# A change to a kernel

A Trainium2 kernel in raw Bass. Each change is traced through the code before it is run; then its result is given, and at the end why.

## The inputs

The reference program's inputs, by name, type and shape:

~~~text
x: float32 [2048, 256]
adj: int32 [2048, 2048]
L0_gnn_w_self: float32 [256, 256]
L0_gnn_w_neigh: float32 [256, 256]
L0_ffn_ln1_g: float32 [256]
L0_ffn_ln1_b: float32 [256]
L0_ffn_Wq: float32 [256, 256]
L0_ffn_bq: float32 [256]
L0_ffn_Wk: float32 [256, 256]
L0_ffn_bk: float32 [256]
L0_ffn_Wv: float32 [256, 256]
L0_ffn_bv: float32 [256]
L0_ffn_Wo: float32 [256, 256]
L0_ffn_bo: float32 [256]
L0_ffn_gate_W: float32 [256, 8]
L0_ffn_gate_b: float32 [8]
L0_ffn_W1: float32 [8, 256, 1024]
L0_ffn_b1: float32 [8, 1024]
L0_ffn_W2: float32 [8, 1024, 256]
L0_ffn_b2: float32 [8, 256]
~~~

## The kernel

This version passes the check below. Parts that the changes do not touch are left out, as marked.

~~~python
import concourse.bass as bass
from concourse import mybir
from contextlib import ExitStack
F32 = mybir.dt.float32
F16 = mybir.dt.float16
I32 = mybir.dt.int32
U32 = mybir.dt.uint32
ALU = mybir.AluOpType
ACT = mybir.ActivationFunctionType
AX = mybir.AxisListType
P = 128
N = 2048
D = 256
H = 8
HD = D // H
E = 8
FF = 4 * D
NT = N // P
KC = D // P
FC = FF // P
GT = 4
NG = NT // GT
GW = GT * P
SLOTS = (N + E * (P - 1)) // P
# ... lines 25 to 27 left out
SCALE = float(HD) ** -0.5
# ... lines 29 to 31 left out
KG = P // HD
class Link:
    def __init__(self, eng, sem):
        self.eng, self.sem, self.base, self.n, self.most = eng, sem, 0, 0, 0
# ... lines 36 to 52 left out
def phase_project(nc, T, dr):
    with ExitStack() as ctx:
        def sb(name, shape, dt=F32):
            return ctx.enter_context(nc.sbuf_tensor(name, shape, dt))
        def ps(name):
            return ctx.enter_context(nc.psum_tensor(name, [P, 512], F32))
        def sem(name):
            return ctx.enter_context(nc.semaphore(name))
        ident, v_all = T["ident"], T["v_all"]
        x_all = sb("x_all", [P, NT, D])
        adj_b = sb("adj_b", [P, GT, N], I32)
        xn0 = sb("xn0", [P, N])
        junk_v = sb("junk_v", [P, N])
        junk_a = sb("junk_a", [P, N])
# ... lines 67 to 85 left out
        xn2_t = sb("xn2_t", [P, KC, GW])
        qk32 = sb("qk32", [P, 2, GW])
        qk16 = sb("qk16", [P, 2, 2, GW], F16)
# ... lines 89 to 94 left out
        x_in, w_in, b_in = sem("x_in"), sem("w_in"), sem("b_in")
# ... lines 96 to 109 left out
        block = ctx.enter_context(nc.Block())
# ... lines 111 to 115 left out
        def _(sp):
            sp.dma_start(x_all[:, :, :], dr["x"].rearrange("(t p) d -> p t d", p=P)).then_inc(x_in, 16)
            for j in range(GT):
                sp.dma_start(adj_b[:, j, :], dr["adj"][j * P:(j + 1) * P, :]).then_inc(adj_in[j], 16)
                if j == 0:
                    for w, src in ((ws, "w_self"), (wn, "w_neigh"), (wq, "Wq"), (wk, "Wk"), (wv, "Wv")):
                        sp.dma_start(w[:, :, :], dr[src].rearrange("(c p) d -> p c d", p=P)).then_inc(w_in, 16)
                    for n, src in enumerate(("bq", "bk")):
                        sp.dma_start(bqk[:, n, :], dr[src].rearrange("(c p) -> p c", p=P),
                                     allow_slow_non_contiguous=True).then_inc(b_in, 16)
            def store_tile(g, j):
                rows = bass.ds(g * GW + j * P, P)
                sp.wait_ge(x1_ready, g * GT + (j + 1))
                sp.dma_start(dr["x1"][rows, :], x1_b[:, j % 2, :]).then_inc(tile_stored[j % 2], 16)
                sp.wait_ge(xn2_ready, g * GT + (j + 1))
                sp.dma_start(dr["xn2"][rows, :], xn2_b[:, j % 2, :]).then_inc(tile_stored[j % 2], 16)
            def store_group(g):
                cols = bass.ds(g * GW if isinstance(g, int) else sp.snap(g * GW), GW)
                for c in range(2 * KC):
                    sp.wait_ge(qk_split, g * (2 * KC) + (c + 1))
                    dst = dr["qh"] if c < KC else dr["kh"]
# ... lines 137 to 139 left out
            with sp.Fori(1, NG) as g:
                for j in range(GT):
                    sp.wait_ge(adj_summed, g * GT + (j - GT + 1))
                    sp.wait_ge(adj_counted, g * GT + (j - GT + 1))
                    sp.dma_start(adj_b[:, j, :], dr["adj"][bass.ds(g * GW + j * P, P), :]).then_inc(adj_in[j], 16)
# ... lines 145 to 183 left out
        def _(dve):
            link = Link(dve, dve_chain)
            dve.wait_ge(x_in, 16)
            with dve.Fori(0, NT) as t:
                nc.vector.bn_stats(stats[:, bass.ds(t, 1), :].rearrange("p a s -> p (a s)"),
                                   x_all[:, bass.ds(t, 1), :].rearrange("p a d -> p (a d)")).then_inc(dve_chain, 1)
# ... lines 190 to 205 left out
            dve.wait_ge(w_in, 16 * N_WEIGHTS)
# ... lines 207 to 211 left out
            def second(g, j):
                par = slice(j % 2, j % 2 + 1)
# ... lines 214 to 218 left out
            def body(g):
                for j in range(GT):
                    link.at(START if first(g, j) else g * (GT * PER) + (START + j * PER - 1))
                    one = bass.ds(g * GT + j, 1)
# ... lines 223 to 258 left out
        def _(pe):
            pe.wait_ge(consts, 3)
            pe.wait_ge(w_in, 16 * N_WEIGHTS)
            for kc in range(KC):
                for dc in range(KC):
                    last = nc.tensor.transpose(ps_x[:, kc * D + dc * P:kc * D + (dc + 1) * P],
                                               ws[:, dc, kc * P:(kc + 1) * P], ident[:, :])
# ... lines 266 to 273 left out
            def body(g):
                for j in range(GT):
# ... lines 276 to 278 left out
                    for kc in range(KC):
                        last = nc.tensor.transpose(ps_t1[:, kc * P:(kc + 1) * P], xn_b[:, j % 2, kc * P:(kc + 1) * P],
# ... lines 281 to 284 left out
                    for kc in range(KC):
                        last = nc.tensor.matmul(ps_g[j % 2][:, 0:D], xnt_b[:, j % 2, kc, :], ws_t[:, kc, :],
                                                start=kc == 0, stop=kc == KC - 1)
# ... lines 288 to 292 left out
            def second(g, j):
# ... lines 294 to 296 left out
                for kc in range(KC):
                    last = nc.tensor.transpose(ps_t2[:, kc * P:(kc + 1) * P], xn2_b[:, j % 2, kc * P:(kc + 1) * P],
# ... lines 299 to 302 left out
                for kc in range(KC):
                    last = nc.tensor.matmul(ps_v[:, 0:D], xn2_t[:, kc, j % GT * P:(j % GT + 1) * P], wv[:, kc, :],
                                            start=kc == 0, stop=kc == KC - 1)
                last.then_inc(v_done, 1)
            def queries_keys(g):
                for c in range(2 * KC):
                    w = wq if c < KC else wk
                    wait(pe, qk_hi, g * (2 * KC) + (c - 1))
                    for kc in range(KC):
                        last = nc.tensor.matmul(ps_q[c % 2][:, :], w[:, kc, (c % KC) * P:(c % KC + 1) * P],
                                                xn2_t[:, kc, :], start=kc == 0, stop=kc == KC - 1)
# ... lines 314 to 318 left out
        def _(act):
            act.wait_ge(spread, 1)
            nc.scalar.activation(ws_t[:, :, :].rearrange("p a b -> p (a b)"), ps_x[:, :], ACT.Copy).then_inc(spread_out, 1)
            for g, bank in enumerate((ps_t1, ps_t2, ps_g[0], ps_g[1])):
                act.wait_ge(spread, g + 2)
                nc.scalar.activation(xn0[:, g * GW:(g + 1) * GW], bank[:, :], ACT.Copy).then_inc(spread_out, 1)
# ... lines 325 to 343 left out
            def second(g, j):
# ... lines 345 to 352 left out
                nc.scalar.activation(v_all[:, bass.ds(g * GT + j, 1), :, :].rearrange("p a h d -> p (a h) d"),
                                     ps_v[:, 0:D].rearrange("p (h d) -> p h d", h=H), ACT.Copy).then_inc(v_out, 1)
# ... lines 355 to 366 left out
def phase_attend(nc, T, dr):
    UNITS, LAST = H * NG, H * NG - 1
    QW = 3 * HD
# ... lines 370 to 372 left out
    with ExitStack() as ctx:
        def sb(name, shape, dt=F32):
            return ctx.enter_context(nc.sbuf_tensor(name, shape, dt))
        def sem(name):
            return ctx.enter_context(nc.semaphore(name))
        ident, v_all = T["ident"], T["v_all"]
        q_st = sb("q_st", [P, NG, GW], F16)
        k_st = sb("k_st", [P, 2, N], F16)
        p_ring = sb("p_ring", [P, PR, GW])
        stage = sb("stage", [P, 2, FF])
        max_part = sb("max_part", [P, PIECES])
        max_col = sb("max_col", [P, GT])
        max_row = sb("max_row", [GT, 2, P], F16)
        v_head = sb("v_head", [P, 2, NT, HD])
        ones = sb("ones_b", [P, HD])
        add_up = sb("add_up", [P, HD])
        o_raw, d_raw = sb("o_raw", [P, GW]), sb("d_raw", [P, GW])
        inv, o_unit = sb("inv", [P, P]), sb("o_unit", [P, P])
        ps_m = [ctx.enter_context(nc.psum_tensor(f"ps_m{n}", [P, 512], F32)) for n in range(2)]
        ps_e = [ctx.enter_context(nc.psum_tensor(f"ps_e{n}", [P, 512], F32)) for n in range(2)]
        ps_o = ctx.enter_context(nc.psum_tensor("ps_o", [P, 512], F32))
        ps_d = ctx.enter_context(nc.psum_tensor("ps_d", [P, 512], F32))
        ps_s = ctx.enter_context(nc.psum_tensor("ps_s", [P, 512], F32))
        ps_r = ctx.enter_context(nc.psum_tensor("ps_r", [P, 512], F32))
        q_in = [sem(f"q_in{c}") for c in range(NG)]
        row_in = [sem(f"row_in{c}") for c in range(NG)]
        k_in, k_const = sem("k_in"), sem("k_const")
        piece_done, piece_max = sem("piece_done"), [sem(f"piece_max{n}") for n in range(2)]
        max_ready, max_turned, row_ready = sem("max_ready"), sem("max_turned"), sem("row_ready")
        scores_done, probs_ready = sem("scores_done"), sem("probs_ready")
# ... lines 403 to 409 stand in the diff
        def ge(eng, s, b, n, per, extra):
            if isinstance(b, int):
                if per * (4 * b + n) + extra > 0:
                    eng.wait_ge(s, per * (4 * b + n) + extra)
            else:
                eng.wait_ge(s, b * (4 * per) + (per * n + extra))
        def head_ge(eng, s, b, n, per, extra=0):
            eng.wait_ge(s, (b + n // NG + 1) * per + extra if isinstance(b, int) else b * per + (per * (n // NG + 1) + extra))
        def over_units(eng, step):
            step(0, 0)
            with eng.Fori(0, H - 1) as b:
                for n in range(1, NG + 1):
                    step(b, n)
            for n in range(1, NG):
                step(H - 1, n)
        def exists(b, n):
            return not isinstance(b, int) or NG * b + n < UNITS
# ... lines 427 to 431 left out
        def _(sp):
            def load_q(b, n):
                c, head = n % NG, b + n // NG
                for part, row in ((0, 0), (1, HD), (0, 2 * HD)):
                    sp.dma_start(q_st[row:row + HD, c, :],
                                 dr["qh"][part, bass.ds(head * HD, HD), c * GW:(c + 1) * GW]).then_inc(q_in[c], 16)
            def load_k(head, parity):
                for part, row in ((0, 0), (0, HD), (1, 2 * HD)):
                    sp.dma_start(k_st[row:row + HD, parity, :],
                                 dr["kh"][part, bass.ds(head * HD, HD), :]).then_inc(k_in, 16)
            def store_row(b, n):
                c = n % NG
                for part in range(2):
                    sp.dma_start(q_st[QW + part:QW + part + 1, c, :], max_row[:, part, :]).then_inc(row_in[c], 16)
# ... lines 446 to 453 stand in the diff
                    load_q(b, n + 3)
                if n == 1 and exists(b, NG):
                    load_k(b + 1, bass.ds((b + 1) % 2, 1))
                if exists(b, n + 1):
                    ge(sp, row_ready, b, n, 1, 2)
# ... lines 459 to 481 stand in the diff
            pool.wait_ge(k_const, 1)
            nc.gpsimd.memset(ones[:, :], 1.0).then_inc(ones_ready, 1)
            pool.wait_ge(ones_ready, 1)
            with pool.Fori(0, E) as e:
                one = bass.ds(e, 1)
                for c in range(4):
                    pool.wait_ge(stage_in[c % 2], 16)
                    pool.sem_clear(stage_in[c % 2])
                    raw = stage[:, c % 2, :]
                    if c < KC:
                        hi, lo = (T[w][:, one, c, :].rearrange("p a f -> p (a f)") for w in ("w1h", "w1l"))
# ... lines 493 to 500 left out
                    nc.gpsimd.tensor_tensor(lo, raw, hi, ALU.subtract).then_inc(w_split, 1)
        @block.tensor
        def _(pe):
            def piece_of_maxima(b, n, j):
# ... lines 505 to 508 left out
                ge(pe, piece_max[j % 2], b, n, PIECES // 2, j // 2)
                par = bass.ds((b + n // NG) % 2, 1)
                nc.tensor.matmul(ps_m[j % 2][:, :], q_st[0:QW, c, (j // NG) * P:(j // NG + 1) * P],
                                 k_st[0:QW, par, (j % NG) * GW:(j % NG + 1) * GW].rearrange("p a k -> p (a k)"),
                                 start=True, stop=True).then_inc(piece_done, 1)
            def turn_maxima(b, n):
                ge(pe, max_ready, b, n, 1, 1)
                ge(pe, row_ready, b, n, 1, 0)
                nc.tensor.transpose(ps_r[0:GT, 0:P], max_col[:, :], ident[:, :]).then_inc(max_turned, 1)
            def values(b, n, g):
                ge(pe, probs_ready, b, n, NT, KG * (g + 1))
                if g == 0:
                    ge(pe, o_copied, b, n, 1, 0)
# ... lines 522 to 525 left out
                for i in range(KG):
                    j = KG * g + i
                    m = nc.tensor.matmul(ps_o[i * HD:(i + 1) * HD, :], v_head[:, min(n % NG, 1), j, :], p_ring[:, j % PR, :],
                                         start=g == 0, stop=g == GROUPS - 1, skip_group_check=True)
                m.then_inc(values_done, 1)
            def sums(b, n, g):
                if g == 0:
                    ge(pe, d_copied, b, n, 1, 0)
                for i in range(KG):
                    m = nc.tensor.matmul(ps_d[i * HD:(i + 1) * HD, :], ones[:, :], p_ring[:, (KG * g + i) % PR, :],
                                         start=g == 0, stop=g == GROUPS - 1, skip_group_check=True)
                m.then_inc(sums_done, 1)
            def over_column_tiles(b, n):
                ge(pe, o_copied, b, n, 1, 1)
                ge(pe, d_copied, b, n, 1, 1)
                ge(pe, o_normed, b, n, 1, 0)
                for g in range(GT):
                    nc.tensor.matmul(ps_s[g * HD:(g + 1) * HD, 0:P], add_up[:, :], o_raw[:, g * P:(g + 1) * P],
                                     start=True, stop=True, skip_group_check=True)
                for g in range(GT):
                    m = nc.tensor.matmul(ps_s[g * HD:(g + 1) * HD, P:2 * P], add_up[:, :], d_raw[:, g * P:(g + 1) * P],
                                         start=True, stop=True, skip_group_check=True)
                m.then_inc(added_up, 1)
            def step(b, n):
                c = n % NG
                par = bass.ds((b + n // NG) % 2, 1)
                for j in range(NT):
                    if j == 0:
                        head_ge(pe, row_in[c], b, n, 32)
                    ge(pe, probs_ready, b, n, NT, j - 1)
# ... lines 556 to 558 left out
                    if exists(b, n + 2):
# ... lines 560 to 566 left out
                    if j == 5 and exists(b, n + 1):
# ... lines 568 to 571 left out
            for j in range(NT):
                piece_of_maxima(0, 0, j)
            turn_maxima(0, 0)
            for j in range(NT):
                piece_of_maxima(0, 1, j)
            pe.wait_ge(ones_ready, 1)
            pe.wait_ge(add_ready, 1)
            over_units(pe, step)
            values(H - 1, NG - 1, GROUPS - 1)
            sums(H - 1, NG - 1, GROUPS - 1)
            over_column_tiles(H - 1, NG - 1)
        @block.scalar
# ... lines 584 to 590 stand in the diff
                    dst = stage[:, c % 2, :].rearrange("p (f d) -> p f d", d=D)
                    src = w2[:, one, (c - KC) * 4:(c - KC + 1) * 4, :].rearrange("p a f d -> p (a f) d")
                act.dma_start(dst, src).then_inc(stage_in[c % 2], 16)
            def copy_values(b, n):
                ge(act, values_done, b, n, GROUPS, GROUPS)
                ge(act, added_up, b, n, 1, 0)
                nc.scalar.activation(o_raw[:, :], ps_o[:, :], ACT.Copy).then_inc(o_copied, 1)
            def step(b, n):
                for j in range(NT):
                    ge(act, scores_done, b, n, NT, j + 1)
                    if j % KG == 0:
                        ge(act, sums_done, b, n, GROUPS, j // KG - 1)
                    nc.scalar.activation(p_ring[:, j % PR, :], ps_e[j % 2][:, :], ACT.Exp,
# ... lines 604 to 611 stand in the diff
        def _(dve):
            def reduce_piece(b, n, i):
                if i == 0:
                    ge(dve, max_ready, b, n, 1, 0)
                ge(dve, piece_done, b, n, PIECES, i + 1)
                nc.vector.tensor_reduce(max_part[:, i:i + 1], ps_m[i % 2][:, :], AX.X, ALU.max).then_inc(piece_max[i % 2], 1)
            def join_maxima(b, n):
                for s in piece_max:
                    ge(dve, s, b, n, PIECES // 2, PIECES // 2)
                ge(dve, max_turned, b, n, 1, 0)
                nc.vector.tensor_reduce(max_col[:, :], max_part[:, :].rearrange("p (q a) -> p q a", q=GT), AX.X,
                                        ALU.max).then_inc(max_ready, 1)
            def make_row(b, n):
                ge(dve, max_turned, b, n, 1, 1)
                if not (isinstance(b, int) and NG * b + n == 0):
                    head_ge(dve, row_in[(n - 1) % NG], b, n - 1, 32)
                nc.vector.tensor_scalar(max_row[:, 0, :], ps_r[0:GT, 0:P], 1.0 / MS, None, ALU.mult).then_inc(row_hi, 1)
                ge(dve, row_hi, b, n, 1, 1)
                nc.vector.scalar_tensor_tensor(max_row[:, 1, :], ps_r[0:GT, 0:P], 1.0 / MS, max_row[:, 0, :],
                                               ALU.mult, ALU.subtract).then_inc(row_ready, 1)
            def copy_sums(b, n):
                ge(dve, sums_done, b, n, GROUPS, GROUPS)
                ge(dve, added_up, b, n, 1, 0)
                nc.vector.tensor_copy(d_raw[:, :], ps_d[:, :]).then_inc(d_copied, 1)
            def normalise(b, n):
# ... lines 637 to 643 stand in the diff
                                        v_all[:, :, bass.ds(head, 1), :].rearrange("p t a d -> p t (a d)"),
                                        1.0, None, ALU.mult).then_inc(v_ready, 1)
            def step(b, n):
                for i in range(PIECES):
                    if exists(b, n + 2):
                        reduce_piece(b, n + 2, i)
                    if i == 5 and exists(b, n + 1):
                        make_row(b, n + 1)
                    if i == 3 and not first(b, n):
                        copy_sums(b, n - 1)
                    if i == 10 and not first(b, n):
                        normalise(b, n - 1)
                    if i == 12 and n == 2 and exists(b, NG):
                        ge(dve, values_done, b, 1, GROUPS, 0)
                        copy_head(b + 1, 0)
                    if i == 12 and n == NG:
                        ge(dve, values_done, b, NG, GROUPS, 0)
                        copy_head(b + 1, 1)
                if exists(b, n + 2):
                    join_maxima(b, n + 2)
            nc.vector.tensor_reduce(add_up[:, :], ident[:, :].rearrange("p (g d) -> p d g", d=HD), AX.X,
                                    ALU.add).then_inc(add_ready, 1)
            copy_head(0, 0)
            copy_head(0, 1)
            for n in range(2):
                for i in range(PIECES):
                    reduce_piece(0, n, i)
                join_maxima(0, n)
                if n == 0:
                    make_row(0, 0)
# ... lines 674 to 679 stand in the diff
            return ctx.enter_context(nc.sbuf_tensor(name, shape, dt))
        def ps(name):
            return ctx.enter_context(nc.psum_tensor(name, [P, 512], F32))
        def sem(name):
# ... lines 684 to 696 stand in the diff
        mean, var, half = sb("mean_c", [P, NT]), sb("var_c", [P, NT]), sb("half_c", [P, NT])
        rstd, nmr = sb("rstd_c", [P, NT]), sb("nmr_c", [P, NT])
        logits = sb("logits", [P, NT, E])
        lmax, den = sb("lmax", [P, NT]), sb("den", [P, NT])
        eq, onehot, ex = sb("eq", [P, NT, E]), sb("onehot", [P, NT, E]), sb("ex", [P, NT, E])
        first = sb("first", [P, NT])
        PAD = NT // 2
        cum = [sb(f"cum{n}", [P, PAD + NT, E]) for n in range(2)]
        many = sb("many", [P, E, NT])
        EPAD = E // 2
        tiles = [sb(f"tiles{n}", [P, EPAD + E]) for n in range(2)]
        base = sb("base", [P, E])
        place, pos_f = sb("place", [P, NT, E]), sb("pos_f", [P, NT])
        below = sb("below", [P, SLOTS, E])
        slot_f = sb("slot_f", [P, SLOTS])
        tri, ones = sb("tri", [P, P]), sb("ones_c", [P, P])
        iota_i = sb("iota_i", [P, E + NT + SLOTS], I32)
        iota_f = sb("iota_f", [P, E + NT + SLOTS])
# ... lines 715 to 721 stand in the diff
        row_stats, var_ready, rstd_ready = sem("row_stats_c"), sem("var_ready_c"), sem("rstd_ready_c")
        nmr_ready, normed, h_ready = sem("nmr_ready"), sem("normed"), sem("h_ready")
        h_turned, ht_ready, gate_done = sem("h_turned"), sem("ht_ready"), sem("gate_done")
        b1_turned, b1_out = sem("b1_turned"), sem("b1_out")
# ... lines 726 to 746 stand in the diff
            nc.gpsimd.memset(ones[:, :], 1.0).then_inc(consts, 1)
            nc.gpsimd.memset(tri[:, :], 1.0).then_inc(consts, 1)
            def rstd_of(g):
                tiles_g = slice(g * GT, (g + 1) * GT)
                pool.wait_ge(var_ready, g + 1)
                nc.gpsimd.tensor_tensor(rstd[:, tiles_g], var[:, tiles_g], T["minus_half"][:, 0:GT],
                                        ALU.pow).then_inc(rstd_ready, 1)
                pool.wait_ge(rstd_ready, g + 1)
            for t in (*cum, *tiles):
                nc.gpsimd.memset(t[:, ...] if len(t.shape) == 2 else t[:, :, :], 0.0).then_inc(consts, 1)
            nc.gpsimd.iota(iota_i[:, 0:E], [[1, E]], base=-E, channel_multiplier=0).then_inc(consts, 1)
            nc.gpsimd.iota(iota_i[:, E:E + NT], [[P, NT]], base=0, channel_multiplier=0).then_inc(consts, 1)
            nc.gpsimd.iota(iota_i[:, E + NT:], [[1, SLOTS]], base=0, channel_multiplier=0).then_inc(consts, 1)
            pool.wait_ge(consts, 9)
            nc.gpsimd.affine_select(out=tri[:, :], in_=tri[:, :], compare_op=ALU.is_gt, fill=0.0,
# ... lines 762 to 768 stand in the diff
                nc.gpsimd.tensor_tensor(xr_all[:, tiles_g, :], xr_all[:, tiles_g, :],
                                        rows["bo"][:, :].unsqueeze(1).to_broadcast([P, GT, D]), ALU.add).then_inc(xr_ready, 1)
                pool.wait_ge(xr_ready, g + 1)
                if g:
                    rstd_of(g - 1)
            rstd_of(NG - 1)
            pool.wait_ge(pos_ready, 1)
            for t in range(NT):
                pool.indirect_dma_start(dr["hs"], bass.IndirectOffsetOnAxis(ap=T["pos"][:, t:t + 1], axis=0),
                                        h_all[:, t, :], None).then_inc(scattered[t % 4], 16)
            for n in range(4):
                pool.wait_ge(scattered[n], 16 * NT // 4)
# ... lines 781 to 787 stand in the diff
            def sum_rows(g):
                for t in range(g * GT, (g + 1) * GT):
                    dve.wait_ge(xr_ready, g + 1)
                    dve.wait_ge(wo_done, t + 1)
                    nc.vector.tensor_tensor(h_all[:, t, :], ps_wo[t % 2][:, 0:D], xr_all[:, t, :], ALU.add).then_inc(y_ready, 1)
                    if t > g * GT:
                        statistics(t - 1)
                statistics((g + 1) * GT - 1)
            def variance(g):
                q = slice(g * GT, (g + 1) * GT)
                dve.wait_ge(row_stats, (g + 1) * GT)
                link(nc.vector.tensor_tensor(mean[:, q], stats[:, q, 1], stats[:, q, 4], ALU.add))
# ... lines 800 to 805 left out
            def minus_mean(g):
                q = slice(g * GT, (g + 1) * GT)
# ... lines 808 to 810 left out
            def scale_shift(g):
                q = slice(g * GT, (g + 1) * GT)
                dve.wait_ge(normed, (g + 1) * GT)
                link(nc.vector.tensor_tensor(h_all[:, q, :], h_all[:, q, :],
                                             rows["ln_g"][:, :].unsqueeze(1).to_broadcast([P, GT, D]), ALU.mult))
                nc.vector.tensor_tensor(h_all[:, q, :], h_all[:, q, :],
                                        rows["ln_b"][:, :].unsqueeze(1).to_broadcast([P, GT, D]), ALU.add).then_inc(h_ready, 1)
# ... lines 818 to 827 left out
            link(nc.vector.tensor_tensor(logits[:, :, :], ps_gate[:, 0:NT * E].rearrange("p (t e) -> p t e", e=E),
                                         gate_b[:, :].unsqueeze(1).to_broadcast([P, NT, E]), ALU.add))
# ... lines 830 to 861 left out
            link(nc.vector.tensor_tensor(base[:, :], base[:, :], ends, ALU.add))
            link(nc.vector.tensor_scalar(base[:, :], base[:, :], float(P), None, ALU.mult))
            link(nc.vector.tensor_tensor(place[:, :, :], ps_b1[:, 0:P].rearrange("p (t e) -> p t e", e=E),
                                         cum_t[:, PAD - 1:PAD + NT - 1, :], ALU.add))
            link(nc.vector.tensor_tensor(place[:, :, :], place[:, :, :], base[:, :].unsqueeze(1).to_broadcast(TE), ALU.add))
            link(nc.vector.tensor_tensor(place[:, :, :], place[:, :, :], onehot[:, :, :], ALU.mult))
            link(nc.vector.tensor_reduce(pos_f[:, :], place[:, :, :], AX.X, ALU.add))
            nc.vector.tensor_copy(T["pos"][:, :], pos_f[:, :]).then_inc(pos_ready, 1)
            link(nc.vector.tensor_tensor(below[:, :, :], ends.unsqueeze(1).to_broadcast([P, SLOTS, E]),
                                         iota_f[:, E + NT:].unsqueeze(2).to_broadcast([P, SLOTS, E]), ALU.is_le))
            link(nc.vector.tensor_reduce(slot_f[:, :], below[:, :, :], AX.X, ALU.add))
            link(nc.vector.tensor_scalar(slot_f[:, :], slot_f[:, :], float(E - 1), None, ALU.min))
# ... lines 874 to 880 stand in the diff
                    if t >= 2:
                        pe.wait_ge(y_ready, t - 1)
                    for kc in range(KC):
                        last = nc.tensor.matmul(ps_wo[t % 2][:, 0:D], ot_all[:, kc, t * P:(t + 1) * P], wo[:, kc, :],
                                                start=kc == 0, stop=kc == KC - 1)
                    last.then_inc(wo_done, 1)
            def turn(t):
                if t >= 2:
                    pe.wait_ge(ht_ready, t - 1)
                for kc in range(KC):
                    last = nc.tensor.transpose(ps_ht[t % 2][:, kc * P:(kc + 1) * P], h_all[:, t, kc * P:(kc + 1) * P],
                                               ident[:, :])
                last.then_inc(h_turned, 1)
            def gate(t):
                pe.wait_ge(ht_ready, t + 1)
                for kc in range(KC):
                    last = nc.tensor.matmul(ps_gate[:, t * E:(t + 1) * E], ht_b[:, t % 2, kc, :], gate_w[:, kc, :],
                                            start=kc == 0, stop=kc == KC - 1)
                last.then_inc(gate_done, 1)
            def turn_and_gate(g):
                pe.wait_ge(h_ready, g + 1)
                for t in range(g * GT, (g + 1) * GT):
                    turn(t)
                    if t > g * GT:
                        gate(t - 1)
                gate((g + 1) * GT - 1)
            for g in range(NG + 2):
                if g < NG:
# ... lines 909 to 915 stand in the diff
            nc.tensor.matmul(ps_b1[:, 0:P], tri[:, :], onehot[:, :, :], start=True, stop=True)
# ... lines 917 to 924 stand in the diff
            def normalise(g):
                act.wait_ge(nmr_ready, g + 1)
                for t in range(g * GT, (g + 1) * GT):
                    nc.scalar.activation(h_all[:, t, :], h_all[:, t, :], ACT.Identity, bias=nmr[:, t:t + 1],
                                         scale=rstd[:, t:t + 1]).then_inc(normed, 1)
            normalise(0)
            for g in range(NG):
                if g < NG - 1:
                    normalise(g + 1)
                for t in range(g * GT, (g + 1) * GT):
                    act.wait_ge(h_turned, t + 1)
# ... lines 936 to 940 left out
            nc.scalar.activation(T["b1_t"][:, :, :].rearrange("p a b -> p (a b)"), ps_b[:, 0:E * FC], ACT.Copy).then_inc(b1_out, 1)
            act.wait_ge(less_max, 1)
            nc.scalar.activation(ex[:, :, :], ex[:, :, :], ACT.Exp).then_inc(exps_ready, 1)
def phase_experts(nc, T, dr):
    HALF = FC // 2
    with ExitStack() as ctx:
        def sb(name, shape, dt=F32):
            return ctx.enter_context(nc.sbuf_tensor(name, shape, dt))
        def ps(name):
            return ctx.enter_context(nc.psum_tensor(name, [P, 512], F32))
        def sem(name):
            return ctx.enter_context(nc.semaphore(name))
# ... lines 953 to 955 left out
        th, tl = sb("th", [P, KC * P], F16), sb("tl", [P, KC * P], F16)
        b1_b = sb("b1_b", [P, FC])
        hid = sb("hid", [P, FC, P])
        hid16 = [sb("hid_h", [P, 2, FC * P], F16), sb("hid_l", [P, 2, FC * P], F16)]
# ... lines 960 to 967 left out
        block = ctx.enter_context(nc.Block())
        def expert(eng, s):
            slot = slot_e[0:1, s:s + 1] if isinstance(s, int) else slot_e[0:1, bass.ds(s, 1)]
# ... lines 971 to 988 left out
        def _(sp):
            def load(s, par):
                if not (isinstance(s, int) and s < 2):
                    sp.wait_ge(turned, s - 1)
                sp.dma_start(tok[:, par, :], dr["hs"][bass.ds(s * P, P), :]).then_inc(tok_in[par], 16)
            def store(s):
                sp.wait_ge(y_ready, s + 1)
                sp.dma_start(dr["ys"][bass.ds(s * P, P), :], y_b[:, :]).then_inc(y_stored, 16)
# ... lines 997 to 1007 left out
        def _(pe):
            def turn_tokens(s, par):
# ... lines 1010 to 1012 left out
                for kc in range(KC):
                    last = nc.tensor.transpose(ps_t[:, kc * P:(kc + 1) * P], tok[:, par, kc * P:(kc + 1) * P], ident[:, :])
                last.then_inc(turned, 1)
            def up(s, e, half):
                if not first(s):
                    pe.wait_ge(gelu_done, s * 2 + (half - 1))
                products = [(w, x, kc) for w, x in (("w1h", th), ("w1h", tl), ("w1l", th)) for kc in range(KC)]
                for f in range(half * HALF, (half + 1) * HALF):
                    for n, (w, x, kc) in enumerate(products):
                        last = nc.tensor.matmul(ps_h[half][:, (f % HALF) * P:(f % HALF + 1) * P],
                                                T[w][:, bass.ds(e, 1), kc, f * P:(f + 1) * P].rearrange("p a f -> p (a f)"),
                                                x[:, kc * P:(kc + 1) * P], start=n == 0, stop=n == len(products) - 1)
                last.then_inc(up_done, 1)
            def down(s, par, e):
# ... lines 1027 to 1030 left out
                for f in range(FC):
                    for x, w in ((0, "w2h"), (0, "w2l"), (1, "w2h")):
                        last = nc.tensor.matmul(ps_y[:, 0:D], hid16[x][:, par, f * P:(f + 1) * P],
                                                T[w][:, bass.ds(e, 1), f, :].rearrange("p a d -> p (a d)"),
                                                start=n == 0, stop=n == 3 * FC - 1)
# ... lines 1036 to 1074 left out
        def _(dve):
# ... lines 1076 to 1082 left out
            def bias(s, e):
                if not first(s):
                    dve.wait_ge(gelu_done, s * 2)
                nc.vector.tensor_copy(b1_b[:, :], T["b1_t"][:, bass.ds(e, 1), :].rearrange("p a f -> p (a f)")).then_inc(b1_ready, 1)
# ... lines 1087 to 1098 left out
            def output(s, e):
# ... lines 1100 to 1102 left out
                nc.vector.scalar_tensor_tensor(y_b[:, :], ps_y[:, 0:D], 1.0 / (TS * WS),
                                               T["b2_bc"][:, bass.ds(e, 1), :].rearrange("p a d -> p (a d)"),
# ... lines 1105 to 1120 left out
def phase_return(nc, T, dr):
    with ExitStack() as ctx:
        def sb(name, shape, dt=F32):
            return ctx.enter_context(nc.sbuf_tensor(name, shape, dt))
        def sem(name):
            return ctx.enter_context(nc.semaphore(name))
        y_all, x1_all = sb("y_all", [P, NT, D]), sb("x1_all", [P, NT, D])
        x1_in, y_in, summed, stored = sem("x1_in"), [sem(f"y_in{g}") for g in range(NG)], sem("summed"), sem("stored")
        block = ctx.enter_context(nc.Block())
        @block.gpsimd
        def _(pool):
            for t in range(NT):
                pool.indirect_dma_start(y_all[:, t, :], None, dr["ys"],
                                        bass.IndirectOffsetOnAxis(ap=T["pos"][:, t:t + 1], axis=0)).then_inc(y_in[t // GT], 16)
# ... lines 1135 to 1143 left out
        def _(sp):
            sp.dma_start(x1_all[:, :, :], dr["x1"].rearrange("(t p) d -> p t d", p=P)).then_inc(x1_in, 16)
            for g in range(NG):
                sp.wait_ge(summed, GT * (g + 1))
                sp.dma_start(dr["out"][g * GW:(g + 1) * GW, :].rearrange("(t p) d -> p t d", p=P),
                             y_all[:, g * GT:(g + 1) * GT, :]).then_inc(stored, 16)
            sp.wait_ge(stored, 16 * NG)
def phase_rest(nc, T, dr, phases):
    with ExitStack() as ctx:
        def sb(name, shape, dt=F32):
            return ctx.enter_context(nc.sbuf_tensor(name, shape, dt))
        for w in ("w1h", "w1l"):
            T[w] = sb(w, [P, E, KC, FF], F16)
        for w in ("w2h", "w2l"):
            T[w] = sb(w, [P, E, FC, D], F16)
        T["pos"] = sb("pos", [P, NT], U32)
        T["gw"] = sb("gw", [P, NT])
# ... lines 1161 to 1168 stand in the diff
                phase_route(nc, T, dr)
            if "D" in phases:
                phase_experts(nc, T, dr)
        if "E" in phases:
            phase_return(nc, T, dr)
def build(nc, a, out, phases="ABCDE"):
    with ExitStack() as ctx:
        def sb(name, shape, dt=F32):
# ... lines 1177 to 1183 stand in the diff
             "minus_half": sb("minus_half", [P, NT]),
             "hs_cleared": ctx.enter_context(nc.semaphore("hs_cleared"))}
        phase_project(nc, T, dr)
        if "B" in phases:
            phase_rest(nc, T, dr, phases)
_INS = {"x": "x", "adj": "adj", "L0_gnn_w_self": "w_self", "L0_gnn_w_neigh": "w_neigh", "L0_ffn_ln1_g": "ln_g",
        "L0_ffn_ln1_b": "ln_b", "L0_ffn_Wq": "Wq", "L0_ffn_bq": "bq", "L0_ffn_Wk": "Wk", "L0_ffn_bk": "bk",
        "L0_ffn_Wv": "Wv", "L0_ffn_bv": "bv", "L0_ffn_Wo": "Wo", "L0_ffn_bo": "bo", "L0_ffn_gate_W": "gate_W",
        "L0_ffn_gate_b": "gate_b", "L0_ffn_W1": "W1", "L0_ffn_b1": "b1", "L0_ffn_W2": "W2", "L0_ffn_b2": "b2"}
def kernel(**inputs):
    import numpy as np
    import concourse.bacc as bacc
# ... lines 1196 to 1198 left out
    for name, short in _INS.items():
        arr = np.ascontiguousarray(inputs[name])
        arrays["in_" + short] = arr
        aps[short] = nc.dram_tensor("in_" + short, arr.shape, mybir.dt.from_np(arr.dtype), kind="ExternalInput").ap()
    out = nc.dram_tensor("out", (N, D), F32, kind="ExternalOutput").ap()
# ... lines 1204 to 1206 left out
~~~

## The check

Each version is built for the chip and then run in the instruction-level simulator with its race detector on. The run must end, and the outputs must be finite and agree with the reference within bounds. A version can fail by a data race, a semaphore race, a deadlock, NaN or inf, wrong values, a read of memory that it has not written, or a refusal by the build. The simulator fills memory that was never written with NaN and refuses most reads of bytes that still belong to an earlier tile. The race detector takes semaphore waits and drains, with what follows from them, as order. Queue order serves between TensorE's matmuls and transposes, except in the row-tile case below; on another engine it does not order a compute instruction's write after an earlier compute instruction's read, whatever the distance. It also counts as data races, when nothing orders them, two engines on one PSUM bank and 32-partition quadrant, reads included; two matmuls from different row tiles of one tiling mode into one bank and quadrant; and two Pool instructions in which different Q7 cores both read or both write the same 16 partitions, the cores being counted from each operand's start partition. A wait on an engine's compute instruction covers its earlier compute instructions. Most reads of SBUF or PSUM bytes last written under another tensor's name are refused, padding included.

## Change 1, to the kernel above

~~~diff
--- before.py
+++ after.py
@@ -403,7 +403,7 @@
         values_done, sums_done = sem("values_done"), sem("sums_done")
         row_hi, ones_ready, v_ready, add_ready = sem("row_hi"), sem("ones_ready"), sem("v_ready"), sem("add_ready")
         o_copied, d_copied, added_up = sem("o_copied"), sem("d_copied"), sem("added_up")
-        inv_ready, o_normed, o_stored = sem("inv_ready"), sem("o_normed"), sem("o_stored")
+        inv_ready, o_normed, o_stored = sem("inv_ready"), sem("o_normed"), T["o_stored"]
         stage_in = [sem("stage_in0"), sem("stage_in1")]
         w_step, w_split = sem("w_step"), sem("w_split")
         block = ctx.enter_context(nc.Block())
@@ -446,8 +446,8 @@
             def store_output(b, n):
                 c, head = (n - 1) % NG, b + (n - 1) // NG
                 ge(sp, o_normed, b, n, 1, 0)
-                sp.dma_start(dr["ot"][bass.ds(head, 1), c, :, :].rearrange("a p q -> p (a q)"),
-                             o_unit[:, :]).then_inc(o_stored, 16)
+                for g in range(GT):
+                    sp.dma_start(dr["ot"][c, g, bass.ds(head * HD, HD), :], o_unit[g * HD:(g + 1) * HD, :]).then_inc(o_stored, 16)
             def step(b, n):
                 ge(sp, scores_done, b, n, NT, 0)
                 if exists(b, n + 3):
@@ -459,23 +459,14 @@
                     store_row(b, n + 1)
                 if not first(b, n):
                     store_output(b, n)
-            def load_heads(heads):
-                for head in heads:
-                    rows_h = slice(head * HD % P, head * HD % P + HD)
-                    sp.dma_start(T["ot_all"][rows_h, head * HD // P, :].rearrange("d (t q) -> d t q", q=P),
-                                 dr["ot"][head, :, :, :].rearrange("c (g d) q -> d (c g) q", d=HD)).then_inc(T["ot_in"], 16)
             load_k(0, bass.ds(0, 1))
+            load_route_weights(sp, T, dr)
             for n in range(3):
                 load_q(0, n)
             sp.wait_ge(row_ready, 1)
             store_row(0, 0)
             over_units(sp, step)
-            sp.wait_ge(o_stored, 16 * NG * (H - 1))
-            load_heads(range(H - 1))
             store_output(H - 1, NG)
-            sp.wait_ge(o_stored, 16 * UNITS)
-            load_heads([H - 1])
-            sp.wait_ge(T["ot_in"], 16 * H)
         @block.gpsimd
         def _(pool):
             nc.gpsimd.memset(k_st[QW:QM, :, :], -MS).then_inc(k_const, 1)
@@ -584,7 +575,7 @@
         def _(act):
             def load_weights(b, n):
                 c, one = n % NG, bass.ds(b + n // NG, 1)
-                ge(act, w_split, b, n, 1, 0 if n == 1 else -1)
+                ge(act, w_split, b, n, 1, -1)
                 if c < KC:
                     dst, src = stage[:, c % 2, :], w1[c, :, one, :].rearrange("p a f -> p (a f)")
                 else:
@@ -604,8 +595,9 @@
                                          scale=SCALE / MS).then_inc(probs_ready, 1)
                     if j == 1 and not first(b, n):
                         copy_values(b, n - 1)
-                    if j == 8:
-                        load_weights(b, n)
+                    if j == 8 and exists(b, n + 1):
+                        load_weights(b, n + 1)
+            load_weights(0, 0)
             over_units(act, step)
             copy_values(H - 1, NG - 1)
         @block.vector
@@ -637,7 +629,7 @@
                 ge(dve, added_up, b, n, 1, 1)
                 nc.vector.reciprocal(inv[:, :], ps_s[:, P:2 * P]).then_inc(inv_ready, 1)
                 ge(dve, inv_ready, b, n, 1, 1)
-                ge(dve, o_stored, b, n, 16, 0)
+                ge(dve, o_stored, b, n, 16 * GT, 0)
                 nc.vector.tensor_tensor(o_unit[:, :], ps_s[:, 0:P], inv[:, :], ALU.mult).then_inc(o_normed, 1)
             def copy_head(head, which):
                 nc.vector.tensor_scalar(v_head[:, which, :, :],
@@ -674,6 +666,18 @@
             over_units(dve, step)
             copy_sums(H - 1, NG - 1)
             normalise(H - 1, NG - 1)
+ROUTE_WEIGHTS = ("bv_col", "wo", "gate_w", "rows", "gate_b", "b1_rows", "w_in")
+N_ROUTE = 8
+def load_route_weights(sp, T, dr):
+    w_in = T["w_in"]
+    sp.dma_start(T["bv_col"][:, :], dr["bv"].rearrange("(c p) -> p c", p=P),
+                 allow_slow_non_contiguous=True).then_inc(w_in, 16)
+    sp.dma_start(T["wo"][:, :, :], dr["Wo"].rearrange("(c p) d -> p c d", p=P)).then_inc(w_in, 16)
+    sp.dma_start(T["gate_w"][:, :, :], dr["gate_W"].rearrange("(c p) e -> p c e", p=P)).then_inc(w_in, 16)
+    for n, row in T["rows"].items():
+        sp.dma_start(row[:, :], dr[n].partition_broadcast(P)).then_inc(w_in, 16)
+    sp.dma_start(T["gate_b"][:, :], dr["gate_b"].partition_broadcast(P)).then_inc(w_in, 16)
+    sp.dma_start(T["b1_rows"][:, :], dr["b1"].rearrange("e (f p) -> (e f) p", p=P)).then_inc(w_in, 16)
 def phase_route(nc, T, dr):
     with ExitStack() as ctx:
         def sb(name, shape, dt=F32):
@@ -684,13 +688,10 @@
             return ctx.enter_context(nc.semaphore(name))
         ident = T["ident"]
         h_all = T["v_all"][:, :, :, :].rearrange("p t h d -> p t (h d)")
-        ot_all = T["ot_all"]
-        bv_col = sb("bv_col", [P, KC])
-        wo = sb("wo", [P, KC, D])
-        gate_w = sb("gate_w", [P, KC, E])
-        rows = {n: sb("row_" + n, [P, D]) for n in ("bo", "ln_g", "ln_b")}
-        gate_b = sb("gate_bb", [P, E])
-        b1_rows = sb("b1_rows", [E * FC, P])
+        ot_all = sb("ot_all", [P, KC, N])
+        b2_bc = T["b2_bc"]
+        b2_in, ot_in = sem("b2_in"), [sem(f"ot_in{g}") for g in range(NG)]
+        bv_col, wo, gate_w, rows, gate_b, b1_rows, w_in = (T[n] for n in ROUTE_WEIGHTS)
         xr_all = sb("xr_all", [P, NT, D])
         ht_b = sb("ht_b", [P, 2, KC, P])
         stats = sb("stats_c", [P, NT, 6])
@@ -715,7 +716,6 @@
         ps_b, ps_b1, ps_gate = ps("ps_b"), ps("ps_b1"), ps("ps_gate")
         ps_ht = [ps("ps_ht0"), ps("ps_ht1")]
         ps_wo = [ps("ps_wo0"), ps("ps_wo1")]
-        w_in, b1_in, b2_in = sem("wo_in"), sem("b1_in"), sem("b2_in")
         xr_in, xr_ready = [sem(f"xr_in{g}") for g in range(NG)], sem("xr_ready")
         consts, chain = sem("consts_c"), sem("dve_chain_c")
         ot_ready, wo_done, y_ready = sem("ot_ready"), sem("wo_done"), sem("y_ready")
@@ -726,21 +726,17 @@
         onehot_ready, counted, less_max, exps_ready = sem("onehot_ready"), sem("counted"), sem("less_max"), sem("exps_ready")
         pos_ready, scattered = sem("pos_ready"), [sem(f"scattered{n}") for n in range(4)]
         block = ctx.enter_context(nc.Block())
-        N_W = 7
         @block.sync
         def _(sp):
-            sp.dma_start(bv_col[:, :], dr["bv"].rearrange("(c p) -> p c", p=P),
-                         allow_slow_non_contiguous=True).then_inc(w_in, 16)
-            sp.dma_start(wo[:, :, :], dr["Wo"].rearrange("(c p) d -> p c d", p=P)).then_inc(w_in, 16)
-            sp.dma_start(gate_w[:, :, :], dr["gate_W"].rearrange("(c p) e -> p c e", p=P)).then_inc(w_in, 16)
-            for n, r in rows.items():
-                sp.dma_start(r[:, :], dr[n].partition_broadcast(P)).then_inc(w_in, 16)
-            sp.dma_start(gate_b[:, :], dr["gate_b"].partition_broadcast(P)).then_inc(w_in, 16)
             for g in range(NG):
+                if g == NG - 1:
+                    sp.wait_ge(T["o_stored"], 16 * GT * H * NG)
+                for kc in range(KC):
+                    sp.dma_start(ot_all[:, kc, g * GW:(g + 1) * GW].rearrange("p (t q) -> p t q", q=P),
+                                 dr["ot"][g, :, kc * P:(kc + 1) * P, :].rearrange("t p q -> p t q")).then_inc(ot_in[g], 16)
                 sp.dma_start(xr_all[:, g * GT:(g + 1) * GT, :],
                              dr["xn2"][g * GW:(g + 1) * GW, :].rearrange("(t p) d -> p t d", p=P)).then_inc(xr_in[g], 16)
-            sp.dma_start(b1_rows[:, :], dr["b1"].rearrange("e (f p) -> (e f) p", p=P)).then_inc(b1_in, 16)
-            sp.dma_start(T["b2_bc"][:, :, :], dr["b2"].partition_broadcast(P)).then_inc(b2_in, 16)
+            sp.dma_start(b2_bc[:, :, :], dr["b2"].partition_broadcast(P)).then_inc(b2_in, 16)
             sp.wait_ge(b2_in, 16)
         @block.gpsimd
         def _(pool):
@@ -762,7 +758,7 @@
                                     base=0, pattern=[[1, P]], channel_multiplier=-1).then_inc(consts, 1)
             nc.gpsimd.tensor_copy(iota_f[:, :], iota_i[:, :]).then_inc(consts, 1)
             pool.wait_ge(consts, 11)
-            pool.wait_ge(w_in, 16 * N_W)
+            pool.wait_ge(w_in, 16 * N_ROUTE)
             for g in range(NG):
                 tiles_g = slice(g * GT, (g + 1) * GT)
                 pool.wait_ge(xr_in[g], 16)
@@ -781,7 +777,7 @@
         @block.vector
         def _(dve):
             link = Link(dve, chain)
-            dve.wait_ge(w_in, 16 * N_W)
+            dve.wait_ge(w_in, 16 * N_ROUTE)
             def statistics(t):
                 dve.wait_ge(y_ready, t + 1)
                 nc.vector.bn_stats(stats[:, t, :], h_all[:, t, :]).then_inc(row_stats, 1)
@@ -874,7 +870,7 @@
             link(nc.vector.tensor_copy(T["slot_e"][:, :], slot_f[:, :]))
         @block.tensor
         def _(pe):
-            pe.wait_ge(w_in, 16 * N_W)
+            pe.wait_ge(w_in, 16 * N_ROUTE)
             def project(g):
                 pe.wait_ge(ot_ready, KC * (g + 1))
                 for t in range(g * GT, (g + 1) * GT):
@@ -909,7 +905,6 @@
                     project(g)
                 if g >= 2:
                     turn_and_gate(g - 2)
-            pe.wait_ge(b1_in, 16)
             nc.tensor.transpose(ps_b[:, 0:E * FC], b1_rows[:, :], ident[0:E * FC, 0:E * FC]).then_inc(b1_turned, 1)
             pe.wait_ge(onehot_ready, 1)
             pe.wait_ge(consts, 10)
@@ -917,8 +912,9 @@
             nc.tensor.matmul(ps_b1[:, P:2 * P], ones[:, :], onehot[:, :, :], start=True, stop=True).then_inc(counted, 1)
         @block.scalar
         def _(act):
-            act.wait_ge(w_in, 16 * N_W)
+            act.wait_ge(w_in, 16 * N_ROUTE)
             for g in range(NG):
+                act.wait_ge(ot_in[g], 16 * KC)
                 for kc in range(KC):
                     nc.scalar.activation(ot_all[:, kc, g * GW:(g + 1) * GW], ot_all[:, kc, g * GW:(g + 1) * GW],
                                          ACT.Identity, bias=bv_col[:, kc:kc + 1]).then_inc(ot_ready, 1)
@@ -1161,8 +1157,12 @@
         T["slot_e"] = sb("slot_e", [P, SLOTS], I32)
         T["b1_t"] = sb("b1_t", [P, E, FC])
         with ExitStack() as inner:
-            T["ot_all"] = inner.enter_context(nc.sbuf_tensor("ot_all", [P, KC, N], F32))
-            T["ot_in"] = inner.enter_context(nc.semaphore("ot_in"))
+            for name in ("o_stored", "w_in"):
+                T[name] = inner.enter_context(nc.semaphore(name))
+            for name, shape in (("bv_col", [P, KC]), ("wo", [P, KC, D]), ("gate_w", [P, KC, E]), ("gate_b", [P, E]),
+                                ("b1_rows", [E * FC, P])):
+                T[name] = inner.enter_context(nc.sbuf_tensor(name + "_t", shape, F32))
+            T["rows"] = {n: inner.enter_context(nc.sbuf_tensor("row_" + n, [P, D], F32)) for n in ("bo", "ln_g", "ln_b")}
             phase_attend(nc, T, dr)
             if "C" in phases:
                 T["b2_bc"] = inner.enter_context(nc.sbuf_tensor("b2_bc", [P, E, D], F32))
@@ -1177,7 +1177,7 @@
             return ctx.enter_context(nc.sbuf_tensor(name, shape, dt))
         dr = dict(a)
         dr["out"] = out
-        for name, shape, dt in (("x1", (N, D), F32), ("xn2", (N, D), F32), ("qh", (2, D, N), F16), ("kh", (2, D, N), F16), ("ot", (H, NG, P, P), F32),
+        for name, shape, dt in (("x1", (N, D), F32), ("xn2", (N, D), F32), ("qh", (2, D, N), F16), ("kh", (2, D, N), F16), ("ot", (NG, GT, D, P), F32),
                                 ("hs", (SLOTS * P, D), F32), ("ys", (SLOTS * P, D), F32)):
             dr[name] = nc.dram_tensor(name + "_scratch", shape, dt).ap()
         T = {"ident": sb("ident", [P, P]), "v_all": sb("v_all", [P, NT, H, HD]),
~~~

### Trace

1. Hunks in order.
- Attend semaphores: `o_stored` now comes from `T`.
- `store_output`: four [32, 128] DMAs per unit into `ot[c, g, head rows, :]`, each adding 16.
- SP tail: `load_heads` and the waits on `o_stored` and `ot_in` are removed; `load_route_weights` follows `load_k`.
- `load_weights`: the wait becomes `-1` throughout, and the call runs one unit ahead, with `load_weights(0, 0)` first.
- `normalise`: `16 * GT` per unit.
- New `load_route_weights`, 8 DMAs on `w_in`.
- Route: `ot_all` becomes local, with `ot_in[g]`; weights come from `T`; `b1_in` is dropped; SP loads `ot` by group, waiting on `o_stored` before the last group.
- `phase_rest`: the weight tensors and two semaphores are allocated around attend. `ot` has shape (NG, GT, D, P).

2. Does the new `ot` layout carry the right values? `o_unit` partition `g*HD + d` holds column tile g of chunk c, feature d of one head. It is stored to `ot[c, g, head*HD + d, :]`. The load takes `ot[g, :, kc*P:(kc+1)*P, :]`, shape (4, 128, 128), as "p t q" into `ot_all[:, kc, g*GW:...]`. Partition p is feature kc*128+p, and column t*128+q of group g is the right token. Each store is 32 partitions by 128 elements on both sides. Values agree.

3. Do the `o_stored` counts hold? `normalise` for unit u waits `64*u`. Unit 0 needs nothing, unit 1 needs 64, unit 17 needs 1088, unit 31 needs 1984. Unit u's stores are issued only after its `o_normed`, so 64*u can be met only by all stores of units 0..u-1. The last `store_output(H - 1, NG)` waits `o_normed` >= 32. The final route wait is 16*4*8*4 = 2048, which matches 32 units of 64.

4. Can route read `ot[0..2]` too early, since only g == 3 waits? SP saw `o_normed` >= 32, and DVE's 32nd normalise had seen `o_stored` >= 1984. Units 0..30 have therefore landed, including chunks 0..2 of head 7. Only chunk 3 of head 7 is outstanding, and it belongs to g = 3, behind the 2048 wait. The DRAM side closes.

5. Does the weight prefetch overwrite `stage` too early? Unit u uses slot u%2, last used by u-2, so `w_split` must reach u-1; the wait is `4*b + n - 1`, exactly that. Trips: u=0 and u=1 wait for nothing; step(0,1) loads u=2 after 1 split; loop trip b=6, n=4 loads (6,5), u=29, c=1, expert 7, after 28. For b=7, n=1 and n=2 load 30 and 31, and n=3 stops by `exists`. All 32 are loaded. `pool.sem_clear(stage_in[c % 2])` precedes the split that Act waits for, so clear and next increment are ordered.

6. Are the route weights complete before use? The DMAs are bv, wo, gate_w, three rows, gate_b and b1_rows: 8, equal to `N_ROUTE = 8`. Pool, DVE, PE and Act wait `16 * N_ROUTE`, all increments on `w_in`. The tensors live in `inner`, outside both phases, so names and bytes survive. PE's transpose of `b1_rows` is covered by that same wait, replacing `b1_in`. Act waits `ot_in[g]` at 32 for KC = 2 DMAs before the bias add.

7. The removed tail took away `sp.wait_ge(o_stored, 16 * UNITS)`. What still orders the last four DMAs' reads of `o_unit`? In attend, nothing follows `store_output(H - 1, NG)`; no engine waits for 2048 there. `o_unit` is freed when the attend ExitStack closes. In route, only SP at g == 3 waits for 2048. A write into the old `o_unit` bytes is therefore closed if it is behind that wait. The lines of `nc.Block` itself are not printed; the Trainium skill says of DMA that the ordering an author has is the completion semaphore, so engines reaching the end of a block does not by itself mean that issued DMAs have read their source.

8. Which bytes did `o_unit` occupy? Count per partition from the point where attend's tensors start, with stack-like allocation. PR is left out, but Act's wait before group G is `j // KG - 1` sums, which releases group G-2; with KG = 4 that is just what a ring of PR = 8 needs. PIECES is 16 (four query tiles by four key pieces). q_st 4096, k_st 8192, p_ring 8*2048 = 16384, stage 8192: 36864. max_part 64, max_col 16 (32 padded), max_row 512, v_head 4096, ones and add_up 256: about 41824. o_raw and d_raw 4096: 45920. inv 512: 46432. So `o_unit` is about 46432 to 46944.

9. Who gets those bytes in route? `b2_bc` starts at the same point: 8192. `ot_all` 16384: 24576. `xr_all` 16384: 40960. `ht_b` 2048: 43008. `stats` 384, five [P, NT] tensors 320: 43712. `logits` 512, `lmax`/`den` 128, `eq`/`onehot`/`ex` 1536, `first` 64: 45952. `cum[0]` is (8+16)*8*4 = 768 bytes, 45952 to 46720; `cum[1]` runs to 47488. The old `o_unit` lies across both.

10. Is the write of `cum` behind the 2048 wait? The writer is Pool: `for t in (*cum, *tiles): nc.gpsimd.memset(...)`. Before it stand only the memsets of `ones` and `tri` and a function definition; `pool.wait_ge(consts, 9)` comes after. No wait on `o_stored` or `ot_in` precedes it. SP meanwhile first issues the loads of groups 0..2 before it even waits for 2048. The memset writes all 128 partitions while the DMAs may still be reading `o_unit`. The earlier version waited for all the stores before leaving attend, so this pair is new.

11. Does the address estimate matter much? Padding to 32 or 64 bytes shifts things by tens of bytes, against a `cum` span of 1536. Had `o_unit` fallen in `xr_all` group 3 or in `ht_b`, it would have been closed: the former is loaded after SP's wait, and the latter is filled after Act has passed `ot_in[3]`. A ring of 12 or more would put it beyond route's tensors. PR = 8 fits the printed wait, and `cum` has no such chain.

12. Weighing: layout, counts, prefetch and weights close. The open access is Pool's early memset of `cum` over bytes that the last output stores still read, with no completion wait between them. It corrupts data only if the DMA is late, but a race detector reports the missing order regardless. The remaining doubt is the unprinted PR and what a block's end waits for. The forecast is a data race at the start of the route phase.

Verdict before the run: it fails with a data race (chance of passing: 20 in 100).

### Result

The version read memory that it had not written, or went out of bounds.

~~~text
RuntimeError: Attempt to read data for sbuf tensor o_unit (id: 78) accessed memory that's potentially conflicting with
  - cum0 (line 684, 
~~~

## Trying a fix

Steps 8 to 10 of the trace found it: the message, cut after "cum0 (line 684,", names `o_unit` read in bytes that now belong to `cum0`. A repair can keep those bytes free until SP's wait for 2048; holding `o_unit` in `inner` retains the overlap, unlike waiting in attend.

~~~diff
--- before.py
+++ after.py
@@ -388,5 +388,5 @@
         add_up = sb("add_up", [P, HD])
         o_raw, d_raw = sb("o_raw", [P, GW]), sb("d_raw", [P, GW])
-        inv, o_unit = sb("inv", [P, P]), sb("o_unit", [P, P])
+        inv, o_unit = sb("inv", [P, P]), T["o_unit"]
         ps_m = [ctx.enter_context(nc.psum_tensor(f"ps_m{n}", [P, 512], F32)) for n in range(2)]
         ps_e = [ctx.enter_context(nc.psum_tensor(f"ps_e{n}", [P, 512], F32)) for n in range(2)]
@@ -1161,5 +1161,5 @@
                 T[name] = inner.enter_context(nc.semaphore(name))
             for name, shape in (("bv_col", [P, KC]), ("wo", [P, KC, D]), ("gate_w", [P, KC, E]), ("gate_b", [P, E]),
-                                ("b1_rows", [E * FC, P])):
+                                ("b1_rows", [E * FC, P]), ("o_unit", [P, P])):
                 T[name] = inner.enter_context(nc.sbuf_tensor(name + "_t", shape, F32))
             T["rows"] = {n: inner.enter_context(nc.sbuf_tensor("row_" + n, [P, D], F32)) for n in ("bo", "ln_g", "ln_b")}
~~~

`o_unit` now outlives attend, and no tensor of route can take its bytes. SP's wait for 16 * GT * H * NG = 2048 in route completes the last reads before `inner` closes. Attend's total is unchanged up to padding, while route's grows by 512 bytes per partition; the printed tensors leave several KiB of the usable 208 KiB. The counts were checked in the trace. A fault hidden behind this one, in left-out lines, is the main remaining risk. Chance of passing: 84 in 100.

The patched version passed the check.

The run confirms that the refused read is gone and that no second fault was behind it; the patched version was not run on a chip. The patch cures the fault by keeping the bytes apart: it adds no wait and keeps the overlap of the last stores with the start of route, for 512 more bytes per partition in route. A Pool wait for 2048 on `T["o_stored"]` before the `cum` memset would also order the pair, at the cost of some overlap.

## Why change 1 failed

The check refuses most reads of bytes last written under another tensor's name. A DMA still in flight when its tensor's scope closes comes under that rule if it reads after another tensor is written there.

Before the change, `sp.wait_ge(o_stored, 16 * UNITS)` in attend held the scope open until every store had read `o_unit`.

A run on a chip can go wrong too (not tried): the DMA page of the Trainium skill gives the completion semaphore as an author's only ordering, so the stores could send zeros.

The trace in hindsight. The cause was found before the run: steps 7 to 10 hold, and the message names one of the two tensors that step 9 placed on the old bytes of `o_unit`.

Step 12 went wrong on the kind of failure. It forecast a data race and did not set the pair against the check's own words, "Most reads of SBUF or PSUM bytes last written under another tensor's name are refused". Here the two accesses bear different names, so a store that reads after the memset stops the run with that refusal.

The timing was weighed only as "if the DMA is late". The stores follow the last `o_normed` with no later wait in attend, the DMA page of the Trainium skill gives about 0.6 µs to first byte on this path, and Pool has only two memsets before `cum`. That made a late read plausible, though the exact order was not computable from the page.

The layout, counts and prefetch of steps 2 to 6 recount correctly, and the patched version passed with them untouched.

To carry over. When a change drops the final completion wait of DMAs that read a scoped SBUF tensor, find which tensor of the next phase takes its bytes and whether its first writer waits for those DMAs. If the new owner has another name, expect the simulator's refused read as well as a race.
